# A change to a kernel

A Trainium2 kernel in Tile. Each change is traced through the code before it is run; then its result is given, and at the end why.

## The inputs

From the reference program:

~~~python
kernel_name = 'mk_seq_postln_d1_jaxref_r2_72dee5'
_drawn_inputs = setup_inputs
def setup_inputs(seed: int=0):
    np.random.seed(seed)
    _w = jnp.asarray
    def _L0_attn_setup():
        import jax, jax.numpy as jnp
        import numpy as np
        D_MODEL = 512
        NUM_HEADS = 16
        B, S = (1, 2048)
        key = jax.random.key(seed)
        kx, kq, kk, kv, ko = jax.random.split(key, 5)
        std = (1.0 / D_MODEL) ** 0.5
        def trunc(k):
            return std * jax.random.truncated_normal(k, -3.0, 3.0, (D_MODEL, D_MODEL), dtype=jnp.float32)
        return {'x': jax.random.normal(kx, (B, S, D_MODEL), dtype=jnp.float32), 'W_Q': trunc(kq), 'W_K': trunc(kk), 'W_V': trunc(kv), 'W_O': trunc(ko)}
    _L0_attn_in = _L0_attn_setup()
    def _L0_ffn_setup():
        import jax, jax.numpy as jnp
        import numpy as np
        B, S, D, E = (2, 1024, 512, 8)
        key = jax.random.key(seed)
        ks = jax.random.split(key, 5)
        x = jax.random.normal(ks[0], (B, S, D), dtype=jnp.float32)
        router_w = jax.random.normal(ks[1], (E, D), dtype=jnp.float32) * 0.02
        router_b = jnp.zeros((E,), dtype=jnp.float32)
        expert_w = jax.random.normal(ks[2], (E, D, D), dtype=jnp.float32) * 0.02
        expert_b = jnp.zeros((E, D), dtype=jnp.float32)
        return {'x': x, 'router_w': router_w, 'router_b': router_b, 'expert_w': expert_w, 'expert_b': expert_b}
    _L0_ffn_in = _L0_ffn_setup()
    _d = {'L0_attn_x': _L0_attn_in['x'], 'L0_attn_W_Q': _L0_attn_in['W_Q'], 'L0_attn_W_K': _L0_attn_in['W_K'], 'L0_attn_W_V': _L0_attn_in['W_V'], 'L0_attn_W_O': _L0_attn_in['W_O'], 'L0_ffn_router_w': _L0_ffn_in['router_w'], 'L0_ffn_router_b': _L0_ffn_in['router_b'], 'L0_ffn_expert_w': _L0_ffn_in['expert_w'], 'L0_ffn_expert_b': _L0_ffn_in['expert_b']}
    _x0 = _d['L0_attn_x']
    _d['L0_attn_x'] = jax.random.normal(jax.random.fold_in(jax.random.key(seed), 1), (8, 1024, 512), dtype=_x0.dtype)
    del _x0
    return _d
def setup_inputs(seed=0):
    import zlib
    import numpy as np
    out = dict(_drawn_inputs(seed))
    spreads = {'L0_ffn_router_b': (0.0, 0.1), 'L0_ffn_expert_b': (0.0, 0.347)}
    factors = {}
    for name, (base, spread) in spreads.items():
        noise = np.random.default_rng([zlib.crc32(name.encode()), seed]).standard_normal(out[name].shape)
        drawn = base * np.exp(spread * noise) if base else spread * noise
        out[name] = jnp.asarray(drawn.astype(out[name].dtype))
    for name, factor in factors.items():
        out[name] = (out[name] * factor).astype(out[name].dtype)
    return out
~~~

## The kernel

This version passes the check below.

~~~python
import math
from contextlib import ExitStack
import concourse.bass as bass
import concourse.tile as tile
from concourse import mybir
from concourse._compat import with_exitstack
from concourse.masks import make_identity
F32 = mybir.dt.float32
BF16 = mybir.dt.bfloat16
I32 = mybir.dt.int32
AF = mybir.ActivationFunctionType
ALU = mybir.AluOpType
AX = mybir.AxisListType
PSUM = bass.MemoryType.PSUM
DRAM = bass.MemoryType.DRAM
P = 128
HD = 32
LATE = 2
EPS = 1e-5
MASKED = -1e30
@with_exitstack
def attn_moe_kernel(ctx: ExitStack, tc: tile.TileContext, x, xT, wqT, wkT, wvT, woT, rwT, rb, ewT, eb, out):
    nc = tc.nc
    B, S, D = x.shape
    E = rwT.shape[1]
    NH = D // HD
    NK = D // P
    HG = P // HD
    NQT = S // P
    TT = B * NQT
    T0 = TT - LATE * NQT
    EARLY = -(-(T0 * P - E * (P - 1)) // P)
    LEFT = T0 - EARLY
    T1 = LATE * NQT + LEFT
    TOKS = (T0, T1)
    NTILE = (EARLY, (T1 * P + E * (P - 1)) // P)
    SLOTS = (T0, NTILE[1])
    NTOK = B * S
    scale = 1.0 / math.sqrt(HD)
    const = ctx.enter_context(tc.tile_pool(name="const", bufs=1))
    dram = ctx.enter_context(tc.tile_pool(name="dram", bufs=1, space=DRAM))
    ps_m = ctx.enter_context(tc.tile_pool(name="ps_m", bufs=4, space=PSUM))
    ps_f = ctx.enter_context(tc.tile_pool(name="ps_f", bufs=1, space=PSUM))
    ps_s = ctx.enter_context(tc.tile_pool(name="ps_s", bufs=1, space=PSUM))
    def bank(name, pool=ps_m):
        return pool.tile([P, 512], F32, tag="bank", name=name)
    ident = const.tile([P, P], F32, name="ident")
    make_identity(nc, ident)
    ident_b = const.tile([P, P], BF16, name="ident_b")
    make_identity(nc, ident_b)
    before = const.tile([P, P], F32, name="before")
    nc.gpsimd.memset(before, 1.0)
    nc.gpsimd.affine_select(
        out=before, in_=before, compare_op=ALU.is_gt, fill=0.0, base=0,
        pattern=[[1, P]], channel_multiplier=-1,
    )
    ones = const.tile([P, P], F32, name="ones")
    nc.gpsimd.memset(ones, 1.0)
    eps = const.tile([P, 1], F32, name="eps")
    nc.gpsimd.memset(eps, EPS)
    rev_i = const.tile([P, E], I32, name="rev_i")
    nc.gpsimd.iota(rev_i, pattern=[[-1, E]], base=E, channel_multiplier=0)
    rev = const.tile([P, E], F32, name="rev")
    nc.vector.tensor_copy(rev, rev_i)
    first_i = const.tile([P, max(NTILE)], I32, name="first_i")
    nc.gpsimd.iota(first_i, pattern=[[P, max(NTILE)]], base=0, channel_multiplier=0)
    first = const.tile([P, max(NTILE)], F32, name="first")
    nc.vector.tensor_copy(first, first_i)
    count_i = const.tile([P, P], I32, name="count_i")
    nc.gpsimd.iota(count_i, pattern=[[1, P]], base=0, channel_multiplier=0)
    count_b = const.tile([P, P], BF16, name="count_b")
    nc.vector.tensor_copy(count_b, count_i)
    nc.gpsimd.iota(count_i[:, 0:1], pattern=[[0, 1]], base=0, channel_multiplier=1)
    own_p = const.tile([P, 1], F32, name="own_p")
    nc.vector.tensor_copy(own_p, count_i[:, 0:1])
    rw_sb = const.tile([P, NK, E], F32, name="rw_sb")
    nc.scalar.dma_start(out=rw_sb, in_=rwT.rearrange("(k p) e -> p k e", p=P))
    rb_sb = const.tile([P, E], F32, name="rb_sb")
    nc.scalar.dma_start(out=rb_sb, in_=rb.to_broadcast([P, E]))
    logits = const.tile([P, TT, E], F32, name="logits")
    big = const.tile([P, E, NK, D], F32, name="big")
    x1 = dram.tile([NTOK, D], F32, name="x1")
    route_p = ctx.enter_context(tc.tile_pool(name="route", bufs=1))
    FIELDS = 6
    rec = [None] * 2
    weight = [None] * 2
    gat = [None] * 2
    sca = [None] * 2
    exp_of = [None] * 2
    def tile3(name, shape, dt=F32):
        return route_p.tile(shape, dt, tag=name, name=name)
    def route(s):
        v = {}
        nt, own = TOKS[s], (T0, LATE * NQT)[s]
        sh, sho, sht = [P, nt, E], [P, own, E], [P, NTILE[s], E]
        lg = logits[:, s * T0 : s * T0 + own, :]
        at = lambda name: tile3(name, [P, T0, E])[:, :nt, :]
        values = tile3(f"r_values{s}", [P, nt, FIELDS], BF16)
        GROUP = 4
        eng = nc.vector if s else nc.gpsimd
        def weights():
            v["top"] = top = tile3("r_top", [P, T0])[:, :own]
            nc.vector.tensor_reduce(top, lg, AX.X, ALU.max)
            v["pr"] = pr = at("r_a")[:, :own]
            nc.vector.tensor_tensor(pr, lg, top.unsqueeze(2).to_broadcast(sho), ALU.subtract)
            nc.scalar.activation(pr, pr, AF.Exp)
        def records_of_tokens():
            top, pr = v["top"], v["pr"]
            den = tile3("r_den", [P, T0])[:, :own]
            nc.vector.tensor_reduce(den, pr, AX.X, ALU.add)
            nc.vector.reciprocal(den, den)
            nc.vector.tensor_tensor(pr, pr, den.unsqueeze(2).to_broadcast(sho), ALU.mult)
            nc.vector.tensor_reduce(top, pr, AX.X, ALU.max)
            nc.vector.tensor_scalar_add(values[:, :own, 0], count_b[:, s * T0 : s * T0 + own], 1.0)
            nc.vector.tensor_copy(values[:, :own, 1], own_p.to_broadcast([P, own]))
            part = tile3("r_part", [P, T0])[:, :own]
            nc.vector.tensor_copy(part, top)
            for i in range(3):
                nc.vector.tensor_copy(values[:, :own, 3 + i], part)
                if i < 2:
                    nc.vector.tensor_tensor(part, part, values[:, :own, 3 + i], ALU.subtract)
            if s:
                nc.vector.tensor_copy(
                    values[:, own:, :], rec[0][:, :, EARLY:].rearrange("p f t -> p t f")
                )
        def expert_of_token():
            top, pr = v["top"], v["pr"]
            oh = at("r_b")[:, :own]
            nc.vector.tensor_tensor(oh, pr, top.unsqueeze(2).to_broadcast(sho), ALU.is_equal)
            nc.vector.tensor_tensor(oh, oh, rev.unsqueeze(1).to_broadcast(sho), ALU.mult)
            nc.vector.tensor_reduce(values[:, :own, 2], oh, AX.X, ALU.max)
        def one_hot():
            v["hot"] = hot = at("r_hot")
            nc.vector.tensor_tensor(
                hot, rev.unsqueeze(1).to_broadcast(sh), values[:, :, 2].unsqueeze(2).to_broadcast(sh),
                ALU.is_equal,
            )
        def count(name, which, ps):
            n = nt * E
            nc.tensor.matmul(
                ps[:, :n], lhsT=which, rhs=v["hot"].rearrange("p t e -> p (t e)"), start=True, stop=True
            )
            v[name] = at(f"r_{name}")
            return lambda: nc.vector.tensor_copy(v[name].rearrange("p t e -> p (t e)"), ps[:, :n])
        def running_sum(step, src, dst):
            src, dst = v[src], at(dst)
            nc.vector.tensor_copy(dst[:, :step, :], src[:, :step, :])
            nc.vector.tensor_tensor(dst[:, step:, :], src[:, step:, :], src[:, : nt - step, :], ALU.add)
            v["src"] = dst
        steps, src = [], "each"
        for i in range(math.ceil(math.log2(nt))):
            steps.append(lambda step=2**i, src=src, dst=("r_a", "r_b")[i % 2]: running_sum(step, src, dst))
            src = "src"
        def less(name, a):
            b = tile3(name, [P, E])
            nc.vector.memset(b[:, 0:1], 0.0)
            nc.vector.tensor_copy(b[:, 1:], a[:, : E - 1])
            return b
        def sum_up(a):
            for e in range(1, E):
                nc.vector.tensor_tensor(a[:, e : e + 1], a[:, e : e + 1], a[:, e - 1 : e], ALU.add)
        def ends():
            cnt_i = tile3("r_cnt_i", [P, E], I32)
            nc.vector.tensor_scalar_add(cnt_i, v["src"][:, nt - 1, :], float(P - 1 if s else 0))
            nc.vector.tensor_scalar(
                cnt_i, cnt_i, 7, 7, ALU.logical_shift_right, ALU.logical_shift_left
            )
            v["end"] = end = tile3(f"r_end{s}", [P, E])
            nc.vector.tensor_copy(end, cnt_i)
            sum_up(end)
            if not s:
                nc.vector.tensor_scalar_min(end, end, float(EARLY * P))
            v["base"] = less("r_base", end)
        def left_over():
            v["full"] = full = tile3("r_full", [P, E])
            nc.vector.tensor_tensor(full, v["end"], v["base"], ALU.subtract)
            past = tile3("r_past", [P, E])
            nc.vector.tensor_tensor(past, v["src"][:, nt - 1, :], full, ALU.subtract)
            sum_up(past)
            v["skip"] = skip = less("r_skip", past)
            nc.vector.tensor_tensor(skip, skip, v["end"], ALU.subtract)
            nc.vector.tensor_scalar_add(skip, skip, float(EARLY * P))
        def place():
            pos = v["src"]
            nc.vector.tensor_tensor(pos, pos, v["each"], ALU.subtract)
            nc.vector.tensor_tensor(pos, pos, v["rank"], ALU.add)
        def place_left_over():
            pos, over = v["src"], v["each"]
            nc.vector.tensor_tensor(over, pos, v["full"].unsqueeze(1).to_broadcast(sh), ALU.is_ge)
            nc.vector.tensor_tensor(over, over, v["skip"].unsqueeze(1).to_broadcast(sh), ALU.mult)
            nc.vector.tensor_tensor(pos, pos, over, ALU.add)
        def slot_of_each():
            pos = v["src"]
            nc.vector.tensor_tensor(pos, pos, v["base"].unsqueeze(1).to_broadcast(sh), ALU.add)
            nc.vector.tensor_tensor(pos, pos, v["hot"], ALU.mult)
            slot = tile3("r_slot", [P, T0])[:, :nt]
            nc.vector.tensor_reduce(slot, pos, AX.X, ALU.add)
            both = tile3("r_both", [P, 2, T0], I32)[:, :, :nt]
            nc.vector.tensor_copy(both[:, 1], slot)
            nc.vector.tensor_scalar(both[:, 0], both[:, 1], 7, None, ALU.logical_shift_right)
            nc.vector.tensor_scalar(both[:, 1], both[:, 1], P - 1, None, ALU.bitwise_and)
            v["at"] = at_b = tile3("r_at", [P, 2, T0], BF16)[:, :, :nt]
            nc.vector.tensor_copy(at_b, both)
        def places(t0):
            n = min(GROUP, nt - t0)
            shp, sht = [P, n, P], [P, n, SLOTS[s]]
            name = ("r_a", "r_b")[t0 // GROUP % 2]
            v["in_tile"] = in_tile = tile3(name, [P, GROUP, P], BF16)[:, :n]
            nc.vector.tensor_tensor(
                in_tile, count_b.unsqueeze(1).to_broadcast(shp),
                v["at"][:, 1, t0 : t0 + n].unsqueeze(2).to_broadcast(shp), ALU.is_equal,
            )
            v["tile"] = tile = tile3("r_hot", [P, GROUP, max(SLOTS)], BF16)[:, :n, : SLOTS[s]]
            nc.vector.tensor_tensor(
                tile, count_b[:, : SLOTS[s]].unsqueeze(1).to_broadcast(sht),
                v["at"][:, 0, t0 : t0 + n].unsqueeze(2).to_broadcast(sht), ALU.is_equal,
            )
        def filled(t0):
            n = min(GROUP, nt - t0)
            sh = [P, FIELDS, SLOTS[s]]
            v["fill"] = fill = []
            for i in range(n):
                if i % 2 == 0:
                    pair = tile3(("r_rank", "r_each")[i // 2], [P, 2, FIELDS, max(SLOTS)], BF16)
                fill.append(pair[:, i % 2, :, : SLOTS[s]])
                eng.tensor_tensor(
                    fill[i], v["tile"][:, i].unsqueeze(1).to_broadcast(sh),
                    values[:, t0 + i].unsqueeze(2).to_broadcast(sh), ALU.mult,
                )
        def to_slots(t0, ps):
            n, in_tile = min(GROUP, nt - t0), v["in_tile"]
            ps = ps[:, : FIELDS * SLOTS[s]].rearrange("p (f j) -> p f j", f=FIELDS)
            for i in range(n):
                nc.tensor.matmul(
                    ps, lhsT=in_tile[:, i], rhs=v["fill"][i], start=(i == 0), stop=(i == n - 1)
                )
            def out():
                if t0 == 0:
                    rec[s] = tile3(f"r_rec{s}", [P, FIELDS, SLOTS[s]])
                    nc.vector.tensor_copy(rec[s], ps)
                else:
                    nc.vector.tensor_tensor(rec[s], rec[s], ps, ALU.add)
                if t0 + GROUP < nt:
                    places(t0 + GROUP)
            return out
        def experts_of_tiles():
            past = tile3("r_b", [P, max(NTILE), E])[:, : NTILE[s]]
            nc.vector.tensor_tensor(
                past, first[:, : NTILE[s]].unsqueeze(2).to_broadcast(sht),
                v["end"].unsqueeze(1).to_broadcast(sht), ALU.is_ge,
            )
            ex = tile3("r_ex", [P, max(NTILE)])[:, : NTILE[s]]
            nc.vector.tensor_reduce(ex, past, AX.X, ALU.add)
            exp_of[s] = tile3(f"r_ex_i{s}", [P, NTILE[s]], I32)
            nc.vector.tensor_scalar_min(exp_of[s], ex, float(E - 1))
        def rows():
            n = NTILE[s]
            r = rec[s][:, :, :n]
            weight[s] = tile3(f"r_weight{s}", [P, n])
            nc.vector.tensor_tensor(weight[s], r[:, 3], r[:, 4], ALU.add)
            nc.vector.tensor_tensor(weight[s], weight[s], r[:, 5], ALU.add)
            row, none = tile3("r_row", [P, max(NTILE)])[:, :n], tile3("r_none", [P, max(NTILE)])[:, :n]
            nc.vector.tensor_scalar(row, r[:, 0], -1.0, float(P), ALU.add, ALU.mult)
            nc.vector.tensor_tensor(row, row, r[:, 1], ALU.add)
            nc.vector.tensor_scalar(none, r[:, 0], 0.0, float(NTOK + P), ALU.is_equal, ALU.mult)
            nc.vector.tensor_tensor(row, row, none, ALU.add)
            sca[s] = tile3(f"r_sca{s}", [P, n], I32)
            nc.vector.tensor_copy(sca[s], row)
            gat[s] = tile3(f"r_gat{s}", [P, n], I32)
            nc.vector.tensor_scalar_min(gat[s], row, float(NTOK - 1))
        def wait():
            pass
        def on_bank(f):
            f.bank = True
            return f
        head = [weights, wait, records_of_tokens, expert_of_token, one_hot]
        head += [on_bank(lambda ps: count("rank", before, ps)), on_bank(lambda ps: count("each", ones, ps))]
        then = steps + [ends] + ([] if s else [left_over]) + [place] + ([] if s else [place_left_over])
        then += [slot_of_each, experts_of_tiles]
        if s:
            then = [lambda fs=then[i : i + 2]: [f() for f in fs] for i in range(0, len(then), 2)]
        for t0 in range(0, nt, GROUP):
            if t0:
                then.append(on_bank(lambda ps, t=t0: to_slots(t - GROUP, ps)))
            else:
                then.append(lambda: places(0))
            then.append(lambda t=t0: filled(t))
        return head + then + [on_bank(lambda ps: to_slots((nt - 1) // GROUP * GROUP, ps)), rows]
    AHEAD = 5
    class experts:
        def __init__(self, raw):
            self.raw = raw
            self.got, self.turned, self.y, self.normed = {}, {}, {}, {}
            self.todo = [(s, j) for s in range(2) for j in range(NTILE[s])]
        def prepare(self, st):
            pool = lambda name, bufs: st.enter_context(tc.tile_pool(name=name, bufs=bufs))
            self.fp, bp = pool("ffn", 4), pool("bias", 1)
            self.bias = bp.tile([P, E, D], F32, name="bias")
            nc.sync.dma_start(out=self.bias.rearrange("p e o -> p (e o)"), in_=eb.to_broadcast([P, E * D]))
        def step(self, i):
            todo = self.todo
            self.fetch(i + AHEAD)
            if i + 1 < len(todo):
                self.turn(*todo[i + 1])
            if i < len(todo):
                self.times(*todo[i])
            if i:
                self.store(*todo[i - 1])
            if i < len(todo):
                self.norm(*todo[i])
        def fetch(self, i):
            if i >= len(self.todo):
                return
            s, j = self.todo[i]
            if i % 2 == 0:
                self.pair = self.raw.tile([P, 2, D], F32, tag="raw", name=f"g_{s}_{j}")
            g = self.pair[:, i % 2]
            nc.gpsimd.indirect_dma_start(
                out=g,
                out_offset=None,
                in_=x1[: NTOK if s else T0 * P, :],
                in_offset=bass.IndirectOffsetOnAxis(ap=gat[s][:, j : j + 1], axis=0),
                bounds_check=(NTOK if s else T0 * P) - 1,
                oob_is_err=True,
            )
            e = nc.values_load(
                exp_of[s][0:1, j : j + 1],
                engines=[mybir.EngineType.PE, mybir.EngineType.DVE],
                min_val=0,
                max_val=E - 1,
                skip_runtime_bounds_check_because="a count of at most E, cut to E - 1",
            )
            self.got[s, j] = g, e
        def turn(self, s, j):
            g, _ = self.got[s, j]
            t_ps = bank(f"gT_ps_{s}_{j}")
            for k in range(NK):
                nc.tensor.transpose(t_ps[:, k * P : (k + 1) * P], g[:, k * P : (k + 1) * P], ident)
            gT = self.fp.tile([P, NK, P], F32, tag="gT", name=f"gT_{s}_{j}")
            nc.scalar.copy(gT.rearrange("p k t -> p (k t)"), t_ps)
            self.turned[s, j] = gT
        def times(self, s, j):
            _, e = self.got[s, j]
            gT = self.turned.pop((s, j))
            self.y[s, j] = y_ps = bank(f"y_{s}_{j}")
            for k in range(NK):
                nc.tensor.matmul(
                    y_ps, lhsT=gT[:, k, :],
                    rhs=big[:, bass.ds(e, 1), k, :].rearrange("p a o -> p (a o)"),
                    start=(k == 0), stop=(k == NK - 1),
                )
        def norm(self, s, j):
            (h, e), y_ps = self.got.pop((s, j)), self.y.pop((s, j))
            t = self.fp.tile([P, D], F32, tag="t", name=f"yt_{s}_{j}")
            nc.vector.tensor_tensor(
                t, y_ps, self.bias[:, bass.ds(e, 1), :].rearrange("p a o -> p (a o)"), ALU.add
            )
            nc.vector.scalar_tensor_tensor(h, t, weight[s][:, j : j + 1], h, ALU.mult, ALU.add)
            stats = self.fp.tile([P, 6], F32, tag="stats", name=f"ystats_{s}_{j}")
            nc.vector.bn_stats(stats, h)
            mv = self.fp.tile([P, 2], F32, tag="mv", name=f"ymv_{s}_{j}")
            nc.vector.bn_aggr(mv, stats)
            rstd = self.fp.tile([P, 1], F32, tag="rstd", name=f"yrstd_{s}_{j}")
            nc.scalar.activation(rstd, mv[:, 1:2], AF.Sqrt, bias=eps)
            self.normed[s, j] = h, mv, rstd
        def store(self, s, j):
            h, mv, rstd = self.normed.pop((s, j))
            nc.vector.reciprocal(rstd, rstd)
            nc.vector.tensor_scalar(mv[:, 0:1], mv[:, 0:1], -1.0, rstd, ALU.mult, ALU.mult)
            nc.scalar.activation(h, h, AF.Identity, bias=mv[:, 0:1], scale=rstd)
            nc.gpsimd.indirect_dma_start(
                out=out,
                out_offset=bass.IndirectOffsetOnAxis(ap=sca[s][:, j : j + 1], axis=0),
                in_=h,
                in_offset=None,
                bounds_check=NTOK - 1,
                oob_is_err=False,
            )
    def attention():
        with ExitStack() as st:
            pool = lambda name, bufs: st.enter_context(tc.tile_pool(name=name, bufs=bufs))
            wp, hp, cp, work, small = pool("w", 1), pool("h", 5), pool("ctx", 1), pool("work", 2), pool("small", 4)
            NRAW = 7
            raw = pool("raw", NRAW)
            st2 = ExitStack()
            pool2 = lambda name, bufs: st2.enter_context(tc.tile_pool(name=name, bufs=bufs))
            vp, prob = pool2("v", 1), pool2("prob", 2)
            NG = NH // HG
            NC = S // 512
            NP = B * NG
            HALF = NQT // 2
            w_sb = {name: big[:, i] for i, name in enumerate(("wq", "wk", "wv"))}
            w_sb["wo"] = wp.tile([P, NK, D], F32, name="wo")
            ewT_todo = list(range(E))
            def load_expert(i):
                ewT_todo.remove(i)
                nc.sync.dma_start(out=big[:, i], in_=ewT[i].rearrange("(k p) o -> p k o", p=P))
            ones_b = const.tile([P, P], BF16, name="ones_b")
            nc.gpsimd.memset(ones_b, 1.0)
            wide_mask = const.tile([P, 640], BF16, name="wide_mask")
            nc.gpsimd.memset(wide_mask, 0.0)
            nc.gpsimd.affine_select(
                out=wide_mask[:, 512:], in_=wide_mask[:, 512:], compare_op=ALU.is_ge, fill=-MASKED,
                base=0, pattern=[[-1, P]], channel_multiplier=1,
            )
            parts = const.tile([P, NQT, HG, HD], BF16, name="parts")
            nc.gpsimd.memset(parts, 0.0)
            rwx = const.tile([P, NK, HD], F32, name="rwx")
            nc.gpsimd.memset(rwx, 0.0)
            rwc = const.tile([P, NK, HD], F32, name="rwc")
            nc.gpsimd.memset(rwc, 0.0)
            power = const.tile([P, HALF], F32, name="power")
            nc.gpsimd.memset(power, -0.5)
            xT_sb, Q, K, V, H, MV, ctxT, mT = {}, {}, {}, {}, {}, {}, {}, {}
            def load_w(name, w, k0=0, k1=NK):
                nc.sync.dma_start(
                    out=w_sb[name][:, k0:k1], in_=w.rearrange("(k p) o -> p k o", p=P)[:, k0:k1]
                )
            def load_x(b, c, k0=0, k1=NK):
                xT_sb[b, c] = big[:, 3 + c]
                nc.sync.dma_start(
                    out=xT_sb[b, c][:, k0:k1],
                    in_=xT[b].rearrange("(k p) s -> p k s", p=P)[:, k0:k1, c * 512 : c * 512 + 512],
                )
            def project(mm, out, rest=None, ks=range(NK)):
                def made(ps):
                    for k in ks:
                        for m in range(0, P, HD):
                            mm(ps[m : m + HD, :], k, slice(m, m + HD), k == ks[0], k == ks[-1])
                    return (lambda: out(ps)), rest
                return made
            def in_halves(project_it, *args):
                return [project_it(*args, ks=range(k, k + NK // 2)) for k in (0, NK // 2)]
            def run(made, name):
                out, rest = made(bank(name, ps_f))
                out()
                if rest:
                    rest()
            def project_qk(n, c, name):
                b, g = divmod(n, NG)
                dst = Q if name == "wq" else K
                if c == 0:
                    at = 2 * (name == "wk")
                    dst[n] = big[:, 5 + n % 3, at : at + 2, :].rearrange("p k t -> p (k t)")
                cols = slice(c * 512, c * 512 + 512)
                def mm(ps, k, m, start, stop):
                    nc.tensor.matmul(
                        ps, lhsT=w_sb[name][:, k, g * P : (g + 1) * P][:, m], rhs=xT_sb[b, c][:, k, :],
                        start=start, stop=stop,
                    )
                def out(ps):
                    if name == "wq":
                        nc.vector.tensor_scalar_mul(dst[n][:, cols], ps, -scale)
                    else:
                        nc.vector.tensor_copy(dst[n][:, cols], ps)
                return project(mm, out)
            v_free = list(range(NQT + HALF))
            v_slot = {}
            def project_v(b, i, ks=range(NK)):
                c, o = divmod(i * P, 512)
                def out(ps):
                    if ks[0] == 0:
                        v_slot[b, i] = v_free.pop(0)
                        V[b, i] = vp.tile([P, D], F32, tag=f"V{v_slot[b, i]}", name=f"V_{b}_{i}")
                        nc.vector.tensor_copy(V[b, i], ps)
                    else:
                        nc.vector.tensor_tensor(V[b, i], ps, V[b, i], ALU.add)
                return project(
                    lambda ps, k, m, start, stop: nc.tensor.matmul(
                        ps, lhsT=xT_sb[b, c][:, k, o : o + P][:, m], rhs=w_sb["wv"][:, k, :],
                        start=start, stop=stop,
                    ),
                    out, ks=ks,
                )
            def part(qt, c0, c1, at=0, to=0):
                return qt, c0, c1, at, to + c0
            m_units = [[part(7, 0, 512)], [part(7, 512, 1024)]]
            m_units += [[part(6, 0, 512)], [part(6, 512, 896), part(0, 0, 128, 384, 896)]]
            m_units += [[part(5, 0, 512)], [part(5, 512, 768), part(1, 0, 256, 256, 768)]]
            m_units += [[part(4, 0, 512)], [part(4, 512, 640), part(2, 0, 384, 128, 640)]]
            m_units += [[part(3, 0, 512)]]
            assert S == 1024 and sum(c1 - c0 for us in m_units for _, c0, c1, _, _ in us) == P * 36
            NU = len(m_units)
            low, lowA, sums, raws = {}, {}, {}, {}
            rows_todo, rows_at, logged, split = [], {}, {}, {}
            def maxima(n, u):
                if u == 0:
                    low[n] = small.tile([P, NQT, HG], F32, tag="low", name=f"low_{n}")
                    lowA[n] = small.tile([P, NQT, HG], F32, tag="lowA", name=f"lowA_{n}")
                    sums[n] = small.tile([P, NQT, HG], F32, tag="sums", name=f"sums_{n}")
                tiles = [bank(f"m_{n}_{u}_{h}") for h in range(HG)]
                for qt, c0, c1, at, _ in m_units[u]:
                    for h in range(HG):
                        r = slice(h * HD, h * HD + HD)
                        nc.tensor.matmul(
                            tiles[h][:, at : at + c1 - c0], lhsT=Q[n][r, qt * P : (qt + 1) * P],
                            rhs=K[n][r, c0:c1], start=True, stop=True,
                        )
                for h in range(HG):
                    if m_units[u][0][1] == 0:
                        raws[n, h] = raw.tile([P, S], F32, tag="raw", name=f"raw_{n}_{u}_{h}")
                    for qt, c0, c1, at, to in m_units[u]:
                        w, last = c1 - c0, c1 == (qt + 1) * P
                        least = low[n] if last else lowA[n]
                        nc.vector.tensor_tensor_reduce(
                            out=raws[n, h][:, to : to + w], in0=tiles[h][:, at : at + w],
                            in1=wide_mask[:, 640 - w :] if last else wide_mask[:, :w],
                            scale=1.0, scalar=lowA[n][:, qt, h : h + 1] if c0 else -MASKED,
                            op0=ALU.add, op1=ALU.min, accum_out=least[:, qt, h : h + 1],
                        )
                        if last:
                            rows_todo.append((n, qt, h, raws[n, h], to - c0))
            HALVES_AT = (NU - 4, NU - 2)
            row_cost = lambda qt: (qt + 1) * P + 230
            LOG, SHORT = 2600, 1900
            per_step = (HG * sum(row_cost(qt) for qt in range(NQT)) + LOG + SHORT * len(HALVES_AT)) / NU
            credit = [0.0]
            def exp_sums(t):
                room = NRAW - (HG if m_units[(t + 1) % NU][0][1] == 0 else 0)
                credit[0] = min(credit[0], 700) + per_step - (SHORT if (t - LEAD) % NU in HALVES_AT else 0)
                while rows_todo:
                    held = len({id(r[3]) for r in rows_todo})
                    if credit[0] < row_cost(rows_todo[0][1]) / 2 and held <= room:
                        break
                    n, qt, h, a, to = rows_todo.pop(0)
                    w = (qt + 1) * P
                    credit[0] -= row_cost(qt)
                    nc.scalar.activation(
                        a[:, to : to + w], a[:, to : to + w], AF.Exp, scale=-1.0, bias=low[n][:, qt, h : h + 1],
                        accum_out=sums[n][:, qt, h : h + 1],
                    )
                    if (qt, h) == (m_units[-1][-1][0], HG - 1):
                        nc.scalar.activation(sums[n], sums[n], AF.Ln)
                        credit[0] -= LOG
                        logged[n] = t
            def split_maxima(n):
                t = sums[n]
                nc.vector.tensor_tensor(t, t, low[n], ALU.subtract)
                nc.vector.tensor_copy(parts[:, :, :, 0], t)
                for i in range(1, 3):
                    nc.vector.tensor_tensor(t, t, parts[:, :, :, i - 1], ALU.subtract)
                    nc.vector.tensor_copy(parts[:, :, :, i], t)
            def turn_maxima(n, ps):
                assert split[n]
                t_ps = ps.bitcast(BF16)
                for qt in range(NQT):
                    nc.tensor.transpose(
                        t_ps[:, qt * P : (qt + 1) * P], parts[:, qt].rearrange("p h d -> p (h d)"), ident_b
                    )
                mT[n] = small.tile([P, S], BF16, tag="mT", bufs=2, name=f"mT_{n}")
                return lambda: nc.vector.tensor_copy(mT[n], t_ps)
            s_units = [((0, 0),), ((0, 1), (0, 3)), ((0, 2), (1, 6)), ((1, 0),), ((1, 4),), ((1, 5), (1, 7))]
            s_units += [((1, j),) for j in range(1, 4)]
            assert len(s_units) == NU
            p_sb = {}
            def blocks(u):
                at = 0
                for c, j in s_units[u]:
                    q0 = max(c * 512, j * P)
                    w = c * 512 + 512 - q0
                    yield c, j, q0, w, at
                    at += w
            def exps(n, u):
                if n == NP - 1 and u % 2:
                    tiles = [bank(f"s_{n}_{u}_{h}") for h in range(HG)]
                    takes = [(slice(h, h + 1), tiles[h].unsqueeze(1)) for h in range(HG)]
                else:
                    first = bank(f"s_{n}_{u}_0", ps_f)
                    others = ps_s.tile([P, HG - 1, 512], F32, tag="s", name=f"s_{n}_{u}")
                    tiles = [first] + [others[:, h] for h in range(HG - 1)]
                    takes = [(slice(0, 1), first.unsqueeze(1)), (slice(1, HG), others)]
                for c, j, q0, w, at in blocks(u):
                    for h in range(HG):
                        r = slice(h * HD, h * HD + 3)
                        nc.tensor.matmul(
                            tiles[h][:, at : at + w], lhsT=ones_b[r, :], rhs=mT[n][r, q0 : q0 + w],
                            start=True, stop=False,
                        )
                    for h in range(HG):
                        r = slice(h * HD, h * HD + HD)
                        nc.tensor.matmul(
                            tiles[h][:, at : at + w], lhsT=K[n][r, j * P : (j + 1) * P],
                            rhs=Q[n][r, q0 : q0 + w], start=False, stop=True,
                        )
                p_sb[n, u] = p = prob.tile([P, HG, 512], F32, tag="p", name=f"p_{n}_{u}")
                for hs, scores in takes:
                    nc.scalar.activation(p[:, hs], scores, AF.Exp, scale=-1.0)
                for c, j, q0, w, at in blocks(u):
                    if j * P >= c * 512:
                        nc.gpsimd.affine_select(
                            out=p[:, :, at : at + P], in_=p[:, :, at : at + P], compare_op=ALU.is_ge,
                            fill=0.0, base=0, pattern=[[0, HG], [1, P]], channel_multiplier=-1,
                        )
            CTX_BUFS = (NG + 1, NG + 3)
            had = {}
            def ctx_of(n, o, w):
                c, o = divmod(o, 512)
                return ctxT[n, c][:, o : o + w]
            def values(n, u, pool=ps_m):
                b, g = divmod(n, NG)
                ps = bank(f"pv_{n}_{u}", pool)
                p = p_sb.pop((n, u))
                parts, end = {}, 0
                for c, j, q0, w, at in blocks(u):
                    new = c not in parts
                    if new:
                        end += w
                        parts[c] = w, end
                    for h in range(HG):
                        ch = (g * HG + h) * HD
                        nc.tensor.matmul(
                            ps[h * HD : h * HD + HD, parts[c][1] - w : parts[c][1]],
                            lhsT=V[b, j][:, ch : ch + HD], rhs=p[:, h, at : at + w],
                            start=new, stop=(c, j) == [x for x in s_units[u] if x[0] == c][-1],
                        )
                    if g == NG - 1 and c == NC - 1:
                        v_free.append(v_slot.pop((b, j)))
                def add():
                    for c, (w, end) in parts.items():
                        if (n, c) not in ctxT:
                            ctxT[n, c] = cp.tile([P, 512], F32, tag=f"ctx{c}", bufs=CTX_BUFS[c], name=f"ctx_{n}_{c}")
                        here = ps[:, end - w : end]
                        new = max(0, had.get((n, c), 512) - (512 - w))
                        if new > 0:
                            nc.vector.tensor_copy(ctxT[n, c][:, 512 - w : 512 - w + new], here[:, :new])
                            had[n, c] = 512 - w
                        if new < w:
                            to = ctxT[n, c][:, 512 - w + new :]
                            nc.vector.tensor_tensor(to, here[:, new:], to, ALU.add)
                return add
            def fetch_h(b, qt):
                if (b, qt) not in H and qt < NQT:
                    H[b, qt] = hp.tile([P, D], F32, tag="h", name=f"h_{b}_{qt}")
                    nc.sync.dma_start(out=H[b, qt], in_=x[b, qt * P : (qt + 1) * P, :])
            rstd = {}
            later = []
            def output(b, qt, ks=range(NK)):
                def out(o_ps):
                    h = H[b, qt]
                    nc.vector.tensor_tensor(h, o_ps, h, ALU.add)
                def rest():
                    if qt == 0:
                        MV[b] = small.tile([P, NQT, 2], F32, tag="mv", name=f"mv_{b}")
                        rstd[b] = small.tile([P, NQT], F32, tag="rstd", name=f"rstd_{b}")
                    stats = small.tile([P, 6], F32, tag="stats", name=f"stats_{b}_{qt}")
                    nc.vector.bn_stats(stats, H[b, qt])
                    nc.vector.bn_aggr(MV[b][:, qt, :], stats)
                    q0 = qt - HALF + 1
                    if q0 % HALF == 0:
                        r = rstd[b][:, q0 : qt + 1]
                        nc.vector.tensor_scalar_add(r, MV[b][:, q0 : qt + 1, 1], EPS)
                        nc.gpsimd.tensor_tensor(r, r, power[:, :HALF], ALU.pow)
                        later.extend(lambda q=q: normalize(b, q) for q in range(q0, qt + 1))
                        if qt == NQT - 1:
                            later.insert(1, lambda: finish_logits(b))
                made = project(
                    lambda ps, k, m, start, stop: nc.tensor.matmul(
                        ps, lhsT=ctx_of(b * NG + k, qt * P, P)[:, m], rhs=w_sb["wo"][:, k, :],
                        start=start, stop=stop,
                    ),
                    out, rest if ks[-1] == NK - 1 else None, ks,
                )
                def fetch_and_make(ps):
                    fetch_h(b, qt)
                    fetch_h(b, qt + 1)
                    return made(ps)
                return fetch_and_make
            def normalize(b, qt):
                h, t = H.pop((b, qt)), b * NQT + qt
                nc.vector.tensor_scalar(
                    h, h, MV[b][:, qt, 0:1], rstd[b][:, qt : qt + 1], ALU.subtract, ALU.mult
                )
                nc.sync.dma_start(out=x1[t * P : (t + 1) * P, :], in_=h)
            def center_router():
                ps = bank("rw_mean")
                for k in range(NK):
                    nc.tensor.matmul(ps[:, :E], lhsT=ones, rhs=rw_sb[:, k, :], start=(k == 0), stop=(k == NK - 1))
                mean = small.tile([P, E], F32, tag="rw_mean", bufs=1, name="rw_mean_sb")
                nc.vector.tensor_scalar_mul(mean, ps[:, :E], 1.0 / D)
                for k in range(NK):
                    nc.vector.tensor_tensor(rwx[:, k, :E], rw_sb[:, k, :], mean, ALU.subtract)
            def router_of_ctx(k):
                cell = {}
                def turn(ps):
                    for o in range(NK):
                        nc.tensor.transpose(
                            ps[:, o * P : (o + 1) * P], w_sb["wo"][:, k, o * P : (o + 1) * P], ident
                        )
                    cell["t"] = hp.tile([P, D], F32, tag="h", name=f"woT_{k}")
                    return (lambda: nc.vector.tensor_copy(cell["t"], ps)), None
                def times(ps):
                    for o in range(NK):
                        nc.tensor.matmul(
                            ps[:, :E], lhsT=cell["t"][:, o * P : (o + 1) * P], rhs=rwx[:, o, :E],
                            start=(o == 0), stop=(o == NK - 1),
                        )
                    return (lambda: nc.vector.tensor_copy(rwc[:, k, :E], ps[:, :E])), None
                return [turn, times]
            L = {}
            LW = S // NK
            def logits_part(b, ks, of_x, ps):
                ps = ps[:, :LW]
                for k in ks:
                    for j in range(NK):
                        c, o = divmod(j * LW, 512)
                        rhs = xT_sb[b, c][:, k, o : o + LW] if of_x else ctx_of(b * NG + k, j * LW, LW)
                        nc.tensor.matmul(
                            ps[j * HD : (j + 1) * HD, :], lhsT=(rwx if of_x else rwc)[:, k, :], rhs=rhs,
                            start=(k == ks[0]), stop=(k == ks[-1]),
                        )
                def out():
                    if b not in L:
                        L[b] = work.tile([P, LW], F32, tag="l", name=f"l_{b}")
                        nc.vector.tensor_copy(L[b], ps)
                    else:
                        nc.vector.tensor_tensor(L[b], ps, L[b], ALU.add)
                return out
            def turn_logits(b, ps):
                ps = ps[:, : NQT * E]
                n = LW // P
                for o in range(n):
                    nc.tensor.matmul(
                        ps[:, o * NK * E : (o + 1) * NK * E], lhsT=L[b][:, o * P : (o + 1) * P],
                        rhs=ident.rearrange("p (j r) -> p j r", r=HD)[:, :, :E], start=True, stop=True,
                    )
                return lambda: nc.vector.tensor_copy(
                    logits[:, b * NQT : (b + 1) * NQT, :].rearrange("p (j o) e -> p j o e", o=n),
                    ps.rearrange("p (o j e) -> p j o e", o=n, e=E),
                )
            def finish_logits(b):
                a, sh = logits[:, b * NQT : (b + 1) * NQT, :], [P, NQT, E]
                nc.vector.tensor_tensor(a, a, rstd[b].unsqueeze(2).to_broadcast(sh), ALU.mult)
                nc.vector.tensor_tensor(a, a, rb_sb.unsqueeze(1).to_broadcast(sh), ALU.add)
                if b in (B - LATE - 1, B - 1):
                    pieces.extend(route(b // (B - 1)))
            LEAD = NU + 3
            pieces = []
            free_at = {(NP - 4, 0): [2], (NP - 3, NU - 2): [0, 1, 3, 4]}
            for i in range(3):
                free_at[NP - 3 + i, NU - 1] = [5 + (NP - 3 + i) % 3]
            def maxima_at(t):
                if t < NP * NU:
                    maxima(*divmod(t, NU))
            def after_maxima(t):
                for n in [n for n in logged if logged[n] < t]:
                    del logged[n]
                    split_maxima(n)
                    split[n] = True
            for k in range(NK):
                load_x(0, 0, k, k + 1)
                load_w("wq", wqT, k, k + 1)
            load_w("wk", wkT)
            load_x(0, 1)
            load_w("wv", wvT)
            load_w("wo", woT)
            for c in range(NC):
                for name in ("wq", "wk"):
                    run(project_qk(0, c, name), f"{name}_0_{c}")
            fill = [project_qk(1, c, name) for c in range(NC) for name in ("wq", "wk")]
            fill += [project_v(0, i) for i in range(NQT)]
            for t in range(LEAD):
                maxima_at(t)
                if fill:
                    run(fill.pop(0), f"f_{t}")
                exp_sums(t)
                after_maxima(t)
                if t == LEAD - 1:
                    center_router()
            turn_maxima(0, bank("mT_ps_0"))()
            moe = experts(raw)
            for n in range(NP):
                b, g = divmod(n, NG)
                fill = []
                if n + 2 < NP:
                    fill += [project_qk(n + 2, c, name) for c in range(NC) for name in ("wq", "wk")]
                if b == B - 1 and g < NG - 1:
                    first_qt, end_qt = ((0, HALF), (HALF, HALF + 2), (HALF + 2, NQT))[g]
                    todo = [(output, b - 1, qt) for qt in range(first_qt, end_qt)]
                elif g < 2:
                    todo = [(output, b - 1, qt) for qt in range(g * HALF, (g + 1) * HALF) if b]
                    if not b:
                        fill += [f for k in range(g * 2, g * 2 + 2) for f in router_of_ctx(k)]
                elif b + 1 < B:
                    todo = [(project_v, b + 1, i) for i in range((g - 2) * HALF, (g - 1) * HALF)]
                else:
                    todo = [(output, b, qt) for qt in range(HALF)]
                if len(fill) + len(todo) == NU - 1 and todo:
                    a, c, d, e = [f(*args) for f, *args in todo[:1]] + [in_halves(*todo[1])] + [f(*args) for f, *args in todo[2:]]
                    fill += [a, c[0], d, c[1], e]
                else:
                    fill += [f(*args) for f, *args in todo]
                slots = range(HALF, NU) if n == NP - 1 else range(NU)
                made = dict(zip(slots, fill))
                assert len(made) == len(fill)
                small_ones = {u: [] for u in range(NU)}
                late = HALVES_AT[1]
                if g == 0:
                    if b:
                        small_ones[late].append(lambda ps: logits_part(b - 1, [NG - 1], False, ps))
                    small_ones[late].append(lambda ps: logits_part(b, [0, 1], True, ps))
                elif g == 1:
                    if b:
                        small_ones[HALVES_AT[0]].append(lambda ps: turn_logits(b - 1, ps))
                    small_ones[late].append(lambda ps: logits_part(b, [2, 3], True, ps))
                else:
                    ks = [0, 1] if g == 2 else [2]
                    small_ones[late].append(lambda ps: logits_part(b, ks, False, ps))
                if n + 1 < NP:
                    small_ones[NU - 1].append(lambda ps: turn_maxima(n + 1, ps))
                waits = n >= NP - 2
                for u in range(NU):
                    t = n * NU + u + LEAD
                    exps(n, u)
                    maxima_at(t)
                    if later:
                        later.pop(0)()
                    extra, f = small_ones[u], made.get(u)
                    piece = None
                    if pieces and (not hasattr(pieces[0], "bank") or len(extra) < 2):
                        piece = pieces.pop(0)
                        if hasattr(piece, "bank"):
                            extra, piece = extra + [piece], None
                    outs = []
                    if n == NP - 1:
                        outs.append(values(*divmod(n * NU + u - 1, NU), ps_f if u % 2 and not f else ps_m))
                    if f:
                        out, rest = f(bank(f"f_{n}_{u}", ps_f))
                        outs.append(out)
                    if n == NP - 2 and u:
                        outs.append(values(n, u - 1, ps_m if f else ps_f))
                    for i, e in enumerate(extra):
                        outs.append(e(bank(f"e_{n}_{u}_{i}", ps_m)))
                    if not waits:
                        outs.append(values(n, u))
                    for out in outs:
                        out()
                    exp_sums(t)
                    if f and rest:
                        rest()
                    after_maxima(t)
                    if piece:
                        piece()
                    if g == 1 and b + 1 < B and u == late:
                        for c in range(NC):
                            load_x(b + 1, c)
                    if n == NP - 1 and u > NU - 1 - AHEAD:
                        assert not pieces and not rows_todo
                        moe.fetch(u - NU + AHEAD)
                    if (n, u) in free_at:
                        for i in free_at[n, u]:
                            load_expert(i)
            values(NP - 1, NU - 1)()
            st2.close()
            moe.prepare(st)
            logits_part(B - 1, [NG - 1], False, bank("lc_last"))()
            moe.turn(*moe.todo[0])
            run(output(B - 1, HALF), "o_last_0")
            later.pop(0)()
            assert not ewT_todo
            for i in range(len(moe.todo) + 1):
                qt = HALF + 1 + i
                if qt < NQT:
                    run(output(B - 1, qt), f"o_last_{i + 1}")
                if i == 0:
                    turn_logits(B - 1, bank("lt_last"))()
                assert i + AHEAD != EARLY or not pieces
                moe.step(i)
                if later:
                    later.pop(0)()
                elif pieces:
                    piece = pieces.pop(0)
                    if hasattr(piece, "bank"):
                        piece(bank(f"route_{i}"))()
                    else:
                        piece()
    with tc.manual_schedule():
        attention()
def kernel(L0_attn_x, L0_attn_W_Q, L0_attn_W_K, L0_attn_W_V, L0_attn_W_O,
           L0_ffn_router_w, L0_ffn_router_b, L0_ffn_expert_w, L0_ffn_expert_b):
    import numpy as np
    import concourse.bacc as bacc
    from concourse.bass_utils import run_bass_kernel_spmd
    x = np.asarray(L0_attn_x)
    ew = np.asarray(L0_ffn_expert_w)
    arrays = {
        "x": x,
        "xT": x.transpose(0, 2, 1),
        "wqT": np.asarray(L0_attn_W_Q).T,
        "wkT": np.asarray(L0_attn_W_K).T,
        "wvT": np.asarray(L0_attn_W_V).T,
        "woT": np.asarray(L0_attn_W_O).T,
        "rwT": np.asarray(L0_ffn_router_w).T,
        "rb": np.asarray(L0_ffn_router_b).reshape(1, -1),
        "ewT": ew.transpose(0, 2, 1),
        "eb": np.asarray(L0_ffn_expert_b).reshape(1, -1),
    }
    nc = bacc.Bacc("TRN2", target_bir_lowering=False, num_devices=1)
    ins, args = {}, []
    for name, a in arrays.items():
        a = np.ascontiguousarray(a)
        ins[f"in_{name}"] = a
        args.append(nc.dram_tensor(f"in_{name}", a.shape, mybir.dt.from_np(a.dtype), kind="ExternalInput").ap())
    b, s, d = x.shape
    args.append(nc.dram_tensor("out_0", (b * s, d), F32, kind="ExternalOutput").ap())
    with tile.TileContext(nc) as tc:
        attn_moe_kernel(tc, *args)
    r = run_bass_kernel_spmd(nc, [ins], core_ids=[0])
    return r.results[0]["out_0"].reshape(b, s, d)
~~~

## The check

Each version is built for the chip and then run in the instruction-level simulator with its race detector on. The run must end, and the outputs must be finite and agree with the reference within bounds. A version can fail by a data race, a semaphore race, a deadlock, NaN or inf, wrong values, a read of memory that it has not written, or a refusal by the build. The simulator fills memory that was never written with NaN and refuses most reads of bytes that still belong to an earlier tile. Tile gives a tile its slot at its first write; tiles of one tag take their slots in the order in which the code first writes them, while other ready work may be reordered; a deadlock over slots is found when the kernel is built. The race detector takes semaphore waits and drains, with what follows from them, as order. Queue order serves between TensorE's matmuls and transposes, except in the row-tile case below; on another engine it does not order a compute instruction's write after an earlier compute instruction's read, whatever the distance. It also counts as data races, when nothing orders them, two engines on one PSUM bank and 32-partition quadrant, reads included; two matmuls from different row tiles of one tiling mode into one bank and quadrant; and two Pool instructions in which different Q7 cores both read or both write the same 16 partitions, the cores being counted from each operand's start partition. A wait on an engine's compute instruction covers its earlier compute instructions. Most reads of SBUF or PSUM bytes last written under another tensor's name are refused, padding included.

## Change 1, to the kernel above

~~~diff
--- before.py
+++ after.py
@@ -111,18 +111,20 @@
             nc.vector.reciprocal(den, den)
             nc.vector.tensor_tensor(pr, pr, den.unsqueeze(2).to_broadcast(sho), ALU.mult)
             nc.vector.tensor_reduce(top, pr, AX.X, ALU.max)
+        def numbers():
             nc.vector.tensor_scalar_add(values[:, :own, 0], count_b[:, s * T0 : s * T0 + own], 1.0)
             nc.vector.tensor_copy(values[:, :own, 1], own_p.to_broadcast([P, own]))
+            if s:
+                nc.vector.tensor_copy(
+                    values[:, own:, :], rec[0][:, :, EARLY:].rearrange("p f t -> p t f")
+                )
+        def weight_parts():
             part = tile3("r_part", [P, T0])[:, :own]
-            nc.vector.tensor_copy(part, top)
+            nc.vector.tensor_copy(part, v["top"])
             for i in range(3):
                 nc.vector.tensor_copy(values[:, :own, 3 + i], part)
                 if i < 2:
                     nc.vector.tensor_tensor(part, part, values[:, :own, 3 + i], ALU.subtract)
-            if s:
-                nc.vector.tensor_copy(
-                    values[:, own:, :], rec[0][:, :, EARLY:].rearrange("p f t -> p t f")
-                )
         def expert_of_token():
             top, pr = v["top"], v["pr"]
             oh = at("r_b")[:, :own]
@@ -273,8 +275,9 @@
         def on_bank(f):
             f.bank = True
             return f
-        head = [weights, wait, records_of_tokens, expert_of_token, one_hot]
-        head += [on_bank(lambda ps: count("rank", before, ps)), on_bank(lambda ps: count("each", ones, ps))]
+        head = [weights, wait, records_of_tokens, numbers, expert_of_token, one_hot]
+        head += [on_bank(lambda ps: count("rank", before, ps)), weight_parts]
+        head += [on_bank(lambda ps: count("each", ones, ps))]
         then = steps + [ends] + ([] if s else [left_over]) + [place] + ([] if s else [place_left_over])
         then += [slot_of_each, experts_of_tiles]
         if s:
@@ -409,6 +412,7 @@
             nc.gpsimd.memset(rwx, 0.0)
             rwc = const.tile([P, NK, HD], F32, name="rwc")
             nc.gpsimd.memset(rwc, 0.0)
+            spare = const.tile([P, 1], F32, name="spare")
             power = const.tile([P, HALF], F32, name="power")
             nc.gpsimd.memset(power, -0.5)
             xT_sb, Q, K, V, H, MV, ctxT, mT = {}, {}, {}, {}, {}, {}, {}, {}
@@ -531,6 +535,7 @@
                     )
                     if (qt, h) == (m_units[-1][-1][0], HG - 1):
                         nc.scalar.activation(sums[n], sums[n], AF.Ln)
+                        nc.scalar.activation(spare, eps, AF.Exp)
                         credit[0] -= LOG
                         logged[n] = t
             def split_maxima(n):
@@ -549,8 +554,8 @@
                     )
                 mT[n] = small.tile([P, S], BF16, tag="mT", bufs=2, name=f"mT_{n}")
                 return lambda: nc.vector.tensor_copy(mT[n], t_ps)
-            s_units = [((0, 0),), ((0, 1), (0, 3)), ((0, 2), (1, 6)), ((1, 0),), ((1, 4),), ((1, 5), (1, 7))]
-            s_units += [((1, j),) for j in range(1, 4)]
+            s_units = [((0, 0),), ((0, 1), (0, 3)), ((0, 2), (1, 6)), ((1, 0),), ((1, 5), (1, 7)), ((1, 1),), ((1, 4),)]
+            s_units += [((1, j),) for j in range(2, 4)]
             assert len(s_units) == NU
             p_sb = {}
             def blocks(u):
@@ -827,7 +832,7 @@
                         out, rest = f(bank(f"f_{n}_{u}", ps_f))
                         outs.append(out)
                     if n == NP - 2 and u:
-                        outs.append(values(n, u - 1, ps_m if f else ps_f))
+                        outs.append(values(n, u - 1))
                     for i, e in enumerate(extra):
                         outs.append(e(bank(f"e_{n}_{u}_{i}", ps_m)))
                     if not waits:
~~~

### Trace

1. The hunks, in the diff's order.
 - `records_of_tokens` is split. The id fields and the carry-over copy from `rec[0]` go to `numbers`. The three bf16 weight fields go to `weight_parts`, which reads `v["top"]`. Tags touched are `r_top`, `r_part`, `r_values{s}` and, read for s=1, `r_rec0`.
 - `head` grows from 7 to 9 pieces, with `weight_parts` between the `rank` and `each` counts.
 - A new `spare` [P, 1] F32 in `const`.
 - A new ScalarE `activation(spare, eps, AF.Exp)` after the Ln.
 - `s_units` is reordered: `((1, 5), (1, 7))` at u=4, `((1, 1),)` at u=5, `((1, 4),)` at u=6.
 - For n=30, `values(n, u - 1)` always takes a `ps_m` bank.

2. Constants: NQT=8, TT=64, T0=48, EARLY=ceil(5128/128)=41, LEFT=7, T1=23, NTILE=(41, 30), NU=9, NP=32, LEAD=12, HALVES_AT=(5, 7).

3. Does `top` survive until `weight_parts`? `r_top` is made once per route in `weights` and last written by `nc.vector.tensor_reduce(top, pr, AX.X, ALU.max)` in `records_of_tokens`. `expert_of_token` only reads it, and no other piece names `r_top`. `part` is used only inside `weight_parts`. The value copied is the same as before.

4. Are all six fields of `values` written before they are read?
 - `numbers` writes 0 and 1, `expert_of_token` writes 2, and `weight_parts` writes 3 to 5.
 - `one_hot` reads only `values[:, :, 2]`. For s=1 it needs rows 16..22, and `numbers` fills them from `rec[0][:, :, 41:]`, 7 columns for 23-16=7 rows. `numbers` precedes `one_hot` in `head`.
 - Outside `weight_parts`, the first reader of fields 3 to 5 is `filled(0)`, after the whole head. That read is on Pool for s=0, and Tile orders it after the VectorE writes.
 - `oh` in `r_b` and `pr` in `r_a` keep their order against `running_sum`, whose new tiles of those tags come later.

5. Does route(0), two pieces longer, still end before `assert not pieces and not rows_todo`?
 - Pieces: 9 + (6 steps + `ends`, `left_over`, `place`, `place_left_over`, `slot_of_each`, `experts_of_tiles` = 12) + 24 + 2 = 47.
 - `output(5, 7)` is the ninth fill of n=25, at u=8. `later` was emptied at n=25, u=3. So n=26, u=0 runs `normalize`, and u=1 runs `finish_logits(5)`, which extends `pieces` before that same iteration pops.
 - Turns: 8 in n=26, then 36 in n=27..30, giving 44. The 47th is n=31, u=2. The assert first runs at u=4, where `fetch(0)` needs `gat[0]`.
 - A bank piece is held back only where `len(extra)` is 2, which is n=28, u=7. The piece there has index 8+9+7=24. Indices 9..20 are the twelve, 21 is `places(0)`, 22 `filled(0)`, 23 `to_slots`, 24 `filled(4)`. It takes no bank, so nothing is held. Two turns remain.

6. Does route(1) end in time?
 - Pieces: 9 + (5+1+1+2=9 paired into 5) + 12 + 2 = 28.
 - `later` holds four from `output(7, 3)` at n=31, u=7. They go at u=8, before the loop, at i=0 and at i=1. `output(7, 7)` runs at i=2 and adds five, gone at i=2..6. `finish_logits(7)` is at i=3, so pieces are popped from i=7 to i=34.
 - `assert i + AHEAD != EARLY or not pieces` tests at i=36, and `rows` made `gat[1]` at i=34. `fetch(41)` in `step(36)` finds it. One turn is spare.

7. Is `spare` sound and does it fit?
 - `eps` was filled by `nc.gpsimd.memset(eps, EPS)` long before. The operands are SBUF F32 [P, 1]. `spare` is never read. Its repeated writes are all on ScalarE, and Tile tracks that reuse.
 - Bytes per partition: `const` with `spare` 75488 (`big` 65536, `logits` 2048, `parts` 2048, `wide_mask` 1280, rest 4576); route 13856; `w` 8192; `h` 10240; `ctx` 12*2048=24576; `work` 2048; `small` 6176; `raw` 28672; `v` 24576; `prob` 16384. The sum is 210208.
 - The Trainium skill gives about 208 KiB usable on the SBUF page. The 32 added bytes leave about 2,600.

8. Does the new unit order break the partial copy in `add`?
 - c=1 begins with (1,6) at u=2: w=256, `had`=512, copy [256:512], `had`=256.
 - (1,0) at u=3: w=512, copy [0:256], add [256:512], `had`=0.
 - Unit 4: (1,5) has w=384 and opens parts[1]=(384, 384). (1,7) has w=128 and accumulates into ps columns 256..383. `new` is max(0, 0-128)=0, so all 384 columns are added.
 - (1,1) adds 512, and so do (1,4), (1,2) and (1,3), since q0 is 512 for each. The pair set is the old one.
 - Scores for unit 4 take columns 0..383 and 384..511, exactly one bank. The diagonal masks go to `at`=0 and 384, as `j * P >= c * 512` asks. The second block's start comes after the first block's stop in each bank.

9. Are V slots still free when popped, and fully read?
 - For g=3, projections sit at u=4, 5 (first half), 6, 7 (second half) and 8. New slots are popped at 4, 5, 6 and 8.
 - `values(n, u)` is called before `out()`. Frees are j=6 at u=2, j=0 at u=3, j=5 and 7 at u=4. The pops take 6, 0, 5 and 7, each present.
 - j=0 is also read by c=0, at u=0, earlier. All c=0 pairs lie in units 0..2, ahead of any release of j=0..3. The new V tile's first write waits for those matmuls, already emitted.
 - `V[b+1, 7]`, made at n's u=8, is first read at the next u=4, still later. For b=0 the twelve warm-up fills make all eight.

10. Does n=31 find c=0 of its context complete? `output(7, 0)` is at u=4. The c=0 units 0..2 have their adds emitted by iteration u=3. Closed.

11. Can the n=30 bank change starve `ps_m`, which has 4 banks?
 - `maxima` takes 4, and their VectorE readers are emitted inside it, ahead of later allocations. The score banks are drained likewise by the Exp in `exps`.
 - Pending before `out()` are one `values` bank and at most two extras, since a bank piece joins only if `len(extra) < 2`. That is 3 of 4. `f` keeps `ps_f`.
 - At n=31, u=1 the moved last `to_slots` takes one `ps_m` bank after the four score banks, whose Exp is already emitted. `values` there uses `ps_f`. No cycle of waits.
 - Two live tiles never share a bank, so the collision that the PSUM page of the Trainium skill describes does not arise from the move.

12. Do freed regions of `big` depend on the unit order? `free_at` for slots 5..7 fires at u=8, after all of that pair's `exps` are emitted. The order within the pair does not matter.

13. Weighing. No fault was found. The tightest places are the two piece counts (47 with two turns spare, 28 with one) and the V slots popped in g=3. The riskiest new access is the later read of `v["top"]` with fields 3 to 5 written after `one_hot`. It closes on `filled(0)` being their first reader outside `weight_parts`, after all of `head`. The forecast is a pass.

Verdict before the run: it passes the check (chance of passing: 94 in 100).

### Result

The version passed the check. It also gave the right result on a Trainium2 chip.

## Why change 1 passed

A near version read memory that it had not written, or went out of bounds:

~~~text
RuntimeError: Attempt to read data for sbuf tensor r_values1_19973 (id: 1479) accessed memory that's partially uninitialized
~~~

From that version to this one:

~~~diff
--- before.py
+++ after.py
@@ -115,4 +115,8 @@
             nc.vector.tensor_scalar_add(values[:, :own, 0], count_b[:, s * T0 : s * T0 + own], 1.0)
             nc.vector.tensor_copy(values[:, :own, 1], own_p.to_broadcast([P, own]))
+            if s:
+                nc.vector.tensor_copy(
+                    values[:, own:, :], rec[0][:, :, EARLY:].rearrange("p f t -> p t f")
+                )
         def weight_parts():
             part = tile3("r_part", [P, T0])[:, :own]
@@ -122,8 +126,4 @@
                 if i < 2:
                     nc.vector.tensor_tensor(part, part, values[:, :own, 3 + i], ALU.subtract)
-            if s:
-                nc.vector.tensor_copy(
-                    values[:, own:, :], rec[0][:, :, EARLY:].rearrange("p f t -> p t f")
-                )
         def expert_of_token():
             top, pr = v["top"], v["pr"]
~~~

The split divides the filling of `values` between `numbers` and `weight_parts`. For s=1, `own` is 16 but `nt` is 23, so rows 16 to 22 come only from the copy of `rec[0][:, :, EARLY:]`, 48 - 41 = 7 columns. `one_hot` reads `values[:, :, 2]` over all 23 rows. In this version that copy stands in `numbers`, and `head` lists `numbers, expert_of_token, one_hot`, so every row of field 2 exists before the read. `weight_parts` may come later, because outside it fields 3 to 5 of the own rows are first read in `filled(0)`.

The near version kept the copy at the end of `weight_parts`, which `head` puts after the `rank` count and so after `one_hot`. Field 2 was then written only for rows 0 to 15. The message names `r_values1`, partially uninitialized; the reader is likely the `ALU.is_equal` in `one_hot`, since the message does not name it. `r_values0` is not exposed: there `own` and `nt` are both 48 and no copy is made. The deciding rule, that a read of never-written bytes is refused, comes from the check and the message; the write order comes from the code.

The trace in hindsight. The forecast was right. Step 4 decided it: `numbers` fills rows 16..22 before `one_hot`, which is exactly what the near run lacked. The recount agrees on 47 and 28 pieces, two turns and one to spare, 210208 bytes, and the V slots of 6, 0, 5 and 7. Step 13 names the late weight fields as the riskiest access, while the near run shows that the carry-over copy was the sharper risk; step 4 had closed both. The result settles the doubts over the tight piece counts, the V slots and the bank at n=30 for the simulator, and the chip run gave the right result as well.

To carry over. When a piece that fills a tile is split and one part is moved later, list for each field and each row range its writer and first reader, and include rows that only one route (here s=1, rows `own` to `nt`) fills by a separate copy.
